# A change to a kernel

A Trainium2 kernel in Tile for eight cores. Each change is traced through the code before it is run; then its result is given, and at the end why.

## The inputs

From the reference program:

~~~python
kernel_name = 'mk_perceiver_d1_seqx_r2_7343de'
~~~

The reference program's inputs, by name, type and shape, before any split over the cores:

~~~text
x: bfloat16 [16, 64, 512]
ctx_1024: bfloat16 [16, 1601, 512]
L0_xattn_Wq: bfloat16 [512, 512]
L0_xattn_bq: bfloat16 [512]
L0_xattn_Wkv: bfloat16 [512, 1024]
L0_xattn_bkv: bfloat16 [1024]
L0_xattn_Wout: bfloat16 [512, 512]
L0_xattn_bout: bfloat16 [512]
L0_attn_Wq: bfloat16 [512, 512]
L0_attn_Wk: bfloat16 [512, 512]
L0_attn_Wv: bfloat16 [512, 512]
L0_attn_Wo: bfloat16 [512, 512]
L0_ffn_w1: bfloat16 [8, 2048, 512]
L0_ffn_w2: bfloat16 [8, 512, 1024]
L0_ffn_router_w: bfloat16 [8, 512]
~~~

## The kernel

This version passes the check below.

~~~python
import concourse.bass as bass
from concourse import mybir
from concourse.masks import make_identity
BF = mybir.dt.bfloat16
F32 = mybir.dt.float32
AF = mybir.ActivationFunctionType
ALU = mybir.AluOpType
AX = mybir.AxisListType
GROUPS = [list(range(8))]
SCALE = 32 ** -0.5
LC = 1601
NJ = 13
def input_shard_spec():
    a = ("core_a", "core_b", "hbm")
    return {
        "x": (a, None, None),
        "ctx_1024": (a, None, None),
        "L0_ffn_w1": (a, None, None),
        "L0_ffn_w2": (a, None, None),
    }
class K:
    pass
def setup(tc, ins, k):
    nc = tc.nc
    w = k.w
    k.x16 = [w.tile([64, 512], BF, name=f"x16_{b}") for b in range(2)]
    for b in range(2):
        nc.scalar.dma_start(out=k.x16[b][:], in_=ins["x"][b])
    k.wkv = w.tile([128, 4, 512, 2], BF, name="wkv")
    nc.sync.dma_start(
        out=k.wkv[:].rearrange("p k c two -> p k (c two)"),
        in_=ins["L0_xattn_Wkv"].rearrange("(k p) c -> p k c", p=128),
    )
    k.wq = w.tile([128, 4, 512], BF, name="wq")
    nc.sync.dma_start(out=k.wq[:], in_=ins["L0_xattn_Wq"].rearrange("(k p) c -> p k c", p=128))
    k.ctxT = []
    for b in range(2):
        row = []
        for c in range(4):
            n = 512 if c < 3 else 80
            row.append(k.cx.tile([128, 4, n], BF, name=f"ctxT{b}_{c}"))
        k.ctxT.append(row)
    def load_ctx(b):
        for c in range(4):
            t0, n = (c * 512, 512) if c < 3 else (LC - 80, 80)
            nc.sync.dma_start_transpose(out=k.ctxT[b][c][:], in_=ins["ctx_1024"][b, t0 : t0 + n, :])
    k.bk = w.tile([128, 4, 2], BF, name="bk")
    nc.scalar.dma_start(out=k.bk[:], in_=ins["L0_xattn_bkv"].rearrange("(g p two) -> p g two", p=128, two=2))
    k.bq = w.tile([1, 512], BF, name="bq")
    nc.scalar.dma_start(out=k.bq[:], in_=ins["L0_xattn_bq"].rearrange("(o c) -> o c", o=1))
    k.bout = w.tile([1, 512], BF, name="bout")
    nc.scalar.dma_start(out=k.bout[:], in_=ins["L0_xattn_bout"].rearrange("(o c) -> o c", o=1))
    k.bkvrow = w.tile([1, 1024], BF, name="bkvrow")
    nc.scalar.dma_start(out=k.bkvrow[:], in_=ins["L0_xattn_bkv"].rearrange("(o c) -> o c", o=1))
    k.rw = w.tile([8, 512], BF, name="rw")
    nc.scalar.dma_start(out=k.rw[:], in_=ins["L0_ffn_router_w"][:, :])
    load_ctx(0)
    k.wo = w.tile([128, 2, 2, 512], BF, name="wout")
    wsrc = ins["L0_xattn_Wout"].rearrange("(g p hh d) c -> g hh p d c", g=2, p=4, hh=2, d=32)
    for g in range(2):
        for hh in range(2):
            for p in range(4):
                nc.scalar.dma_start(out=k.wo[32 * p : 32 * p + 32, g, hh, :], in_=wsrc[g, hh, p])
    load_ctx(1)
    k.lin = {}
    for nm in ("Wq", "Wk", "Wv", "Wo"):
        t = w.tile([128, 4, 512], BF, name="lin" + nm)
        nc.sync.dma_start_transpose(out=t[:], in_=ins["L0_attn_" + nm][:, :])
        k.lin[nm] = t
    k.w1T = w.tile([128, 4, 2048], BF, name="w1T")
    for i in range(4):
        nc.sync.dma_start_transpose(
            out=k.w1T[:, :, i * 512 : (i + 1) * 512], in_=ins["L0_ffn_w1"][0, i * 512 : (i + 1) * 512, :]
        )
    k.w2T = w.tile([128, 8, 512], BF, name="w2T")
    nc.sync.dma_start_transpose(out=k.w2T[:], in_=ins["L0_ffn_w2"][0])
    k.ident = w.tile([128, 128], BF, name="ident")
    make_identity(nc, k.ident[:])
    k.id64 = w.tile([128, 64], BF, name="id64")
    nc.vector.tensor_add(k.id64[:], k.ident[:, 0:64], k.ident[:, 64:128])
    k.ones = w.tile([1, 128], BF, name="ones")
    nc.vector.memset(k.ones[:], 1.0)
    k.onecol = w.tile([128, 1], BF, name="onecol")
    nc.vector.memset(k.onecol[:], 1.0)
    k.hm = w.tile([128, 4], F32, name="hm")
    nc.vector.memset(k.hm[:], 0.0)
    for r in range(4):
        nc.vector.memset(k.hm[32 * r : 32 * r + 32, r : r + 1], 1.0)
    k.nhalf = w.tile([128, 1], F32, name="nhalf")
    nc.vector.memset(k.nhalf[:], -0.5)
    k.wv = w.tile([128, 4, 512], BF, name="wv")
    nc.gpsimd.tensor_copy(k.wv[:], k.wkv[:, :, :, 1])
    k.bk32 = w.tile([128, 4], F32, name="bk32")
    nc.vector.tensor_copy(k.bk32[:], k.bk[:, :, 0])
def layernorm(tc, k, src, out_bf, pool, tag):
    nc = tc.nc
    st = pool.tile([64, nc.vector.BN_STATS_DIM], F32, name="st_" + tag, tag="st")
    nc.vector.bn_stats(st[:], src)
    mv = pool.tile([64, nc.vector.BN_AGGR_DIM], F32, name="mv_" + tag, tag="mv")
    nc.vector.bn_aggr(mv[:], st[:])
    ve = pool.tile([64, 2], F32, name="ve_" + tag, tag="ve")
    nc.vector.tensor_scalar(ve[:, 0:1], mv[:, 1:2], 1e-5, None, op0=ALU.add)
    nc.gpsimd.tensor_tensor(ve[:, 1:2], ve[:, 0:1], k.nhalf[0:64, :], op=ALU.pow)
    nc.vector.tensor_scalar(out_bf, src, mv[:, 0:1], ve[:, 1:2], op0=ALU.subtract, op1=ALU.mult)
def transpose64(tc, k, src, dst, psum):
    nc = tc.nc
    tp = psum.tile([128, 4, 64], BF, name="tp", tag="c")
    for i in range(4):
        nc.tensor.transpose(tp[:, i, :], src[:, i * 128 : (i + 1) * 128], k.ident[0:64, 0:64])
    nc.vector.tensor_copy(dst, tp[:])
def queries(tc, k):
    nc = tc.nc
    k.xnT = k.w.tile([128, 4, 2, 64], BF, name="xn1T")
    for b in range(2):
        xn = k.t.tile([64, 512], BF, name="xn1", tag="xn")
        layernorm(tc, k, k.x16[b][:], xn[:], k.t, f"q{b}")
        transpose64(tc, k, xn, k.xnT[:, :, b, :], k.psM)
    k.QT = k.w.tile([128, 4, 2, 64], BF, name="QT")
    qp = k.psM.tile([128, 4, 128], F32, name="qp", tag="c")
    for g in range(4):
        for kt in range(4):
            nc.tensor.matmul(
                qp[:, g, :],
                lhsT=k.wq[:, kt, g * 128 : (g + 1) * 128],
                rhs=k.xnT[:, kt].rearrange("p b t -> p (b t)"),
                start=(kt == 0),
                stop=False,
            )
        nc.tensor.matmul(qp[:, g, :], lhsT=k.bq[:, g * 128 : (g + 1) * 128], rhs=k.ones[:], start=False, stop=True)
    nc.vector.tensor_copy(k.QT[:].rearrange("p g b t -> p g (b t)"), qp[:])
def residual_bias(tc, k):
    nc = tc.nc
    bvp = k.psM.tile([128, 4], F32, name="bvp", tag="c")
    bvperm = k.t.tile([1, 2, 2, 4, 32], BF, name="bvperm", tag="bvperm")
    nc.vector.tensor_copy(
        bvperm[:].rearrange("o g hh p d -> o g p hh d"),
        k.bkvrow[:].rearrange("o (g p hh d two) -> o g p hh d two", g=2, p=4, hh=2, two=2)[:, :, :, :, :, 1],
    ) if False else None
    src = k.bkvrow[:].rearrange("o (g p hh d two) -> o g p hh d two", g=2, p=4, hh=2, two=2)
    for g in range(2):
        for hh in range(2):
            nc.vector.tensor_copy(bvperm[:, g, hh], src[:, g, :, hh, :, 1])
    for g in range(2):
        for hh in range(2):
            i = g * 2 + hh
            nc.tensor.matmul(
                bvp[:, i : i + 1],
                lhsT=bvperm[:, g, hh].rearrange("o p d -> o (p d)"),
                rhs=k.ones[:, 0:1],
                start=True,
                stop=True,
            )
    bvc = k.w.tile([128, 4, 64], BF, name="bvc")
    nc.vector.tensor_copy(bvc[:], bvp[:].unsqueeze(2).to_broadcast([128, 4, 64]))
    rp = k.psM.tile([64, 512], F32, name="rp", tag="c")
    for i in range(4):
        nc.tensor.matmul(rp[:], lhsT=bvc[:, i, :], rhs=k.wo[:, i // 2, i % 2, :], start=(i == 0), stop=False)
    nc.tensor.matmul(rp[:], lhsT=k.ones[:, 0:64], rhs=k.bout[:], start=False, stop=True)
    k.xres = []
    for b in range(2):
        xr = k.w.tile([64, 512], F32, name=f"xres{b}")
        nc.vector.tensor_add(xr[:], rp[:], k.x16[b][:])
        k.xres.append(xr)
def attention(tc, k, b):
    nc = tc.nc
    KT, V = k.KT[b], k.V[b]
    O = k.psA.tile([128, 8, 33], F32, name=f"O{b}", tag="O")
    def kproj(c):
        src = k.ctxT[b][c]
        s0, n, t0 = (0, 512, c * 512) if c < 3 else (15, 65, 1536)
        for g in range(4):
            p = k.psM.tile([128, 512], F32, name="kp", tag="kv")
            for kt in range(4):
                nc.tensor.matmul(
                    p[:, 0:n],
                    lhsT=k.wkv[:, kt, g * 128 : (g + 1) * 128, 0],
                    rhs=src[:, kt, s0 : s0 + n],
                    start=(kt == 0),
                    stop=(kt == 3),
                )
            nc.vector.tensor_scalar(KT[:, g, t0 : t0 + n], p[:, 0:n], k.bk32[:, g : g + 1], None, op0=ALU.add)
    def vproj(jt):
        c = jt // 4
        s0, n = ((jt % 4) * 128, 128) if jt < 12 else (15, 65)
        src = k.ctxT[b][c]
        p = k.psM.tile([128, 512], F32, name="vp", tag="kv")
        for kt in range(4):
            nc.tensor.matmul(
                p[0:n, :], lhsT=src[:, kt, s0 : s0 + n], rhs=k.wv[:, kt, :], start=(kt == 0), stop=(kt == 3)
            )
        nc.vector.tensor_copy(V[0:n, jt, :, 0:32], p[0:n, :].rearrange("p (h d) -> p h d", d=32))
    def scores(u):
        jts = [2 * u, 2 * u + 1] if u < 6 else [12]
        n = 128 if u < 6 else 65
        m = len(jts)
        S = k.psA.tile([128, 4, 2, 4, 64], F32, name="S", tag="S")
        for ji, jt in enumerate(jts):
            for g in range(4):
                for r in range(4):
                    nc.tensor.matmul(
                        S[0:n, r, ji, g, :],
                        lhsT=KT[32 * r : 32 * r + 32, g, jt * 128 : jt * 128 + n],
                        rhs=k.QT[32 * r : 32 * r + 32, g, b, :],
                        start=True,
                        stop=True,
                    )
        P = k.pp.tile([128, 4, 2, 4, 64], BF, name="P", tag="P")
        nc.scalar.activation(P[0:n, :, 0:m], S[0:n, :, 0:m], AF.Exp, scale=SCALE)
        return P, jts, n
    def pv(P, jts, n):
        for ji, jt in enumerate(jts):
            for g in range(4):
                for r in range(4):
                    hh, p = r % 2, 2 * g + r // 2
                    nc.tensor.matmul(
                        O[64 * hh : 64 * hh + 64, p, :],
                        lhsT=P[0:n, r, ji, g, :],
                        rhs=V[0:n, jt, 4 * g + r, :],
                        start=(jt == 0 and g == 0 and r < 2),
                        stop=(jt == 12 and g == 3 and r >= 2),
                        skip_group_check=True,
                    )
    prev = None
    for c in range(4):
        kproj(c)
        for u in ((2 * c, 2 * c + 1) if c < 3 else (6,)):
            cur = scores(u)
            for jt in cur[1]:
                vproj(jt)
            if prev is not None:
                pv(*prev)
            prev = cur
    pv(*prev)
    ri = k.t.tile([128, 8], F32, name="ri", tag="ri")
    nc.vector.reciprocal(ri[:], O[:, :, 32])
    On = k.t.tile([128, 8, 32], BF, name="On", tag="On")
    nc.vector.tensor_tensor(On[:], O[:, :, 0:32], ri[:].unsqueeze(2).to_broadcast([128, 8, 32]), op=ALU.mult)
    return On
def featuremap(tc, k, src, dst, n, shape, tag):
    nc = tc.nc
    mn = k.t.tile(shape, F32, name="fm_mn" + tag, tag="fm_mn" + tag)
    nc.vector.tensor_scalar(mn[:], src, 0.0, None, op0=ALU.min)
    ex = k.t.tile(shape, F32, name="fm_ex" + tag, tag="fm_ex" + tag)
    nc.scalar.activation(ex[:], mn[:], AF.Exp)
    nc.vector.scalar_tensor_tensor(dst, src, 0.0, ex[:], op0=ALU.max, op1=ALU.add)
def chain(tc, k, b, On):
    nc = tc.nc
    ps = k.psM
    tp = ps.tile([128, 2, 128], BF, name="tpo", tag="c")
    for g in range(2):
        nc.tensor.transpose(tp[:, g, :], On[:, 4 * g : 4 * g + 4, :].rearrange("q p d -> q (p d)"), k.ident[:])
    OT = k.t.tile([128, 2, 128], BF, name="OT", tag="OT")
    nc.vector.tensor_copy(OT[:], tp[:])
    xp = ps.tile([64, 512], F32, name="xp", tag="c")
    for g in range(2):
        for hh in range(2):
            nc.tensor.matmul(
                xp[:],
                lhsT=OT[:, g, 64 * hh : 64 * hh + 64],
                rhs=k.wo[:, g, hh, :],
                start=(g == 0 and hh == 0),
                stop=(g == 1 and hh == 1),
            )
    x1 = k.t.tile([64, 512], F32, name="x1", tag="x1")
    nc.vector.tensor_add(x1[:], xp[:], k.xres[b][:])
    xn = k.t.tile([64, 512], BF, name="xn2", tag="xn")
    layernorm(tc, k, x1[:], xn[:], k.t, f"a{b}")
    xT = k.t.tile([128, 4, 64], BF, name="xn2T", tag="xnT")
    transpose64(tc, k, xn, xT[:], ps)
    kp = ps.tile([64, 512], F32, name="lkp", tag="kv")
    for kt in range(4):
        nc.tensor.matmul(kp[:], lhsT=xT[:, kt, :], rhs=k.lin["Wk"][:, kt, :], start=(kt == 0), stop=(kt == 3))
    kf = k.t.tile([64, 512], BF, name="kf", tag="kf")
    featuremap(tc, k, kp[:], kf[:], 64, [64, 512], "k")
    vp = ps.tile([64, 512], F32, name="lvp", tag="kv")
    for kt in range(4):
        nc.tensor.matmul(vp[:], lhsT=xT[:, kt, :], rhs=k.lin["Wv"][:, kt, :], start=(kt == 0), stop=(kt == 3))
    vb = k.t.tile([64, 512], BF, name="vb", tag="vb")
    nc.scalar.activation(vb[:], vp[:], AF.Copy)
    qp = ps.tile([128, 4, 64], F32, name="lqp", tag="c")
    for g in range(4):
        for kt in range(4):
            nc.tensor.matmul(
                qp[:, g, :],
                lhsT=k.lin["Wq"][:, kt, g * 128 : (g + 1) * 128],
                rhs=xT[:, kt, :],
                start=(kt == 0),
                stop=(kt == 3),
            )
    qf = k.t.tile([128, 4, 64], BF, name="qf", tag="qf")
    featuremap(tc, k, qp[:], qf[:], 128, [128, 4, 64], "q")
    kvp = ps.tile([128, 4, 4, 32], F32, name="kvp", tag="kv")
    ksp = ps.tile([128, 4], F32, name="ksp", tag="kv")
    for g in range(4):
        nc.tensor.matmul(
            kvp[:, g].rearrange("p h d -> p (h d)"),
            lhsT=kf[:, g * 128 : (g + 1) * 128],
            rhs=vb[:, g * 128 : (g + 1) * 128],
            start=True,
            stop=True,
        )
        nc.tensor.matmul(
            ksp[:, g : g + 1], lhsT=kf[:, g * 128 : (g + 1) * 128], rhs=k.onecol[0:64, :], start=True, stop=True
        )
    kvbd = k.t.tile([128, 4, 4, 32], BF, name="kvbd", tag="kvbd")
    hm = k.hm[:].unsqueeze(2).to_broadcast([128, 4, 32])
    for g in range(4):
        nc.vector.tensor_tensor(kvbd[:, g], kvp[:, g], hm, op=ALU.mult)
    ksbd = k.t.tile([128, 4, 4], BF, name="ksbd", tag="ksbd")
    nc.vector.tensor_tensor(
        ksbd[:],
        ksp[:].unsqueeze(2).to_broadcast([128, 4, 4]),
        k.hm[:].unsqueeze(1).to_broadcast([128, 4, 4]),
        op=ALU.mult,
    )
    npm = ps.tile([64, 512], F32, name="npm", tag="kv")
    dpm = ps.tile([64, 16], F32, name="dpm", tag="c")
    for g in range(4):
        nc.tensor.matmul(
            npm[:, g * 128 : (g + 1) * 128],
            lhsT=qf[:, g, :],
            rhs=kvbd[:, g].rearrange("p h d -> p (h d)"),
            start=True,
            stop=True,
        )
        nc.tensor.matmul(dpm[:, g * 4 : g * 4 + 4], lhsT=qf[:, g, :], rhs=ksbd[:, g, :], start=True, stop=True)
    rd = k.t.tile([64, 16], F32, name="rd", tag="rd")
    nc.vector.tensor_scalar(rd[:], dpm[:], 1e-6, None, op0=ALU.add)
    nc.vector.reciprocal(rd[:], rd[:])
    at = k.t.tile([64, 16, 32], BF, name="at", tag="at")
    nc.vector.tensor_tensor(
        at[:],
        npm[:].rearrange("p (h d) -> p h d", d=32),
        rd[:].unsqueeze(2).to_broadcast([64, 16, 32]),
        op=ALU.mult,
    )
    aT = k.t.tile([128, 4, 64], BF, name="aT", tag="xnT")
    transpose64(tc, k, at[:].rearrange("p h d -> p (h d)"), aT[:], ps)
    op = ps.tile([64, 512], F32, name="lop", tag="c")
    for kt in range(4):
        nc.tensor.matmul(op[:], lhsT=aT[:, kt, :], rhs=k.lin["Wo"][:, kt, :], start=(kt == 0), stop=(kt == 3))
    x2 = k.t.tile([64, 512], F32, name="x2", tag="x2")
    nc.vector.tensor_add(x2[:], op[:], x1[:])
    x2b = k.t.tile([64, 512], BF, name="x2b", tag="x2b")
    nc.gpsimd.tensor_copy(x2b[:], x2[:])
    x3 = k.t.tile([64, 512], BF, name="xn3", tag="xn")
    layernorm(tc, k, x2[:], x3[:], k.t, f"f{b}")
    pay = k.w.tile([128, 4, 64], BF, name=f"pay{b}")
    transpose64(tc, k, x3, pay[:], ps)
    xl = ps.tile([128, 256], F32, name="xl", tag="c")
    for hh in range(2):
        nc.tensor.matmul(
            xl[64 * hh : 64 * hh + 64, :],
            lhsT=k.ident[0:64, 0:64],
            rhs=x2b[:, hh * 256 : (hh + 1) * 256],
            start=True,
            stop=True,
        )
    k.x2l[b] = k.w.tile([128, 256], BF, name=f"x2l{b}")
    nc.vector.tensor_copy(k.x2l[b][:], xl[:])
    return pay
def allgather(tc, k, every, mine, pat):
    with tc.collective(replica_groups=GROUPS, shared_outs=[every], sems=1) as cc:
        (r,) = cc.sems
        inc = cc.remote_dma_broadcast_einops(every, mine, remote_sem=r, repeat=pat)
        cc.wait_inc(r, inc, acquire=[every])
def alltoall(tc, k, recv, send, pat):
    with tc.collective(replica_groups=GROUPS, shared_outs=[recv], sems=1) as cc:
        (r,) = cc.sems
        inc = cc.remote_dma_broadcast_einops(recv, send, remote_sem=r, rearrange=pat)
        cc.wait_inc(r, inc, acquire=[recv])
def router(tc, k, b, pay):
    nc = tc.nc
    gp = k.psM.tile([128, 8], F32, name="gp", tag="c")
    for hh in range(2):
        for kt in range(4):
            nc.tensor.matmul(
                gp[64 * hh : 64 * hh + 64, :],
                lhsT=pay[:, kt, :],
                rhs=k.rwT[:, kt, :],
                start=(kt == 0),
                stop=(kt == 3),
            )
    lg = k.t.tile([128, 8], F32, name="lg", tag="lg")
    nc.vector.tensor_copy(lg[:], gp[:])
    mx = k.t.tile([128, 8], F32, name="mx", tag="mx")
    nc.vector.max(mx[:], lg[:])
    sh = k.t.tile([128, 8], F32, name="sh", tag="sh")
    nc.vector.tensor_scalar(sh[:], lg[:], mx[:, 0:1], None, op0=ALU.subtract)
    ex = k.t.tile([128, 8], F32, name="rex", tag="rex")
    sm = k.t.tile([128, 1], F32, name="rsm", tag="rsm")
    nc.scalar.activation(ex[:], sh[:], AF.Exp, accum_out=sm[:])
    nc.vector.reciprocal(sm[:], sm[:])
    cb = k.t.tile([128, 8], F32, name="cb", tag="cb")
    nc.vector.scalar_tensor_tensor(cb[:], lg[:], mx[:, 1:2], ex[:], op0=ALU.is_ge, op1=ALU.mult)
    nc.vector.tensor_scalar(cb[:], cb[:], sm[:, 0:1], 0.5, op0=ALU.mult, op1=ALU.mult)
    D = k.w.tile([128, 8, 64], BF, name=f"D{b}")
    for e in range(8):
        nc.vector.tensor_scalar(D[:, e, :], k.id64[:], cb[:, e : e + 1], None, op0=ALU.mult)
    return D
def ffn(tc, k, b, every):
    nc = tc.nc
    y = k.fy.tile([128, 8, 512], BF, name="y", tag="y")
    for i in range(8):
        gp = k.psF.tile([128, 512], F32, name="gate", tag="g")
        up = k.psF.tile([128, 512], F32, name="up", tag="u")
        for dst, off in ((gp, 0), (up, 1024)):
            for kt in range(4):
                nc.tensor.matmul(
                    dst[:],
                    lhsT=k.w1T[:, kt, off + i * 128 : off + (i + 1) * 128],
                    rhs=every[:, :, kt, :],
                    start=(kt == 0),
                    stop=(kt == 3),
                )
        th = k.fy.tile([128, 512], BF, name="th", tag="th")
        nc.scalar.activation(th[:], gp[:], AF.Tanh, scale=0.5)
        sg = k.fy.tile([128, 512], F32, name="sg", tag="sg")
        nc.vector.scalar_tensor_tensor(sg[:], th[:], 1.0, gp[:], op0=ALU.add, op1=ALU.mult)
        nc.vector.tensor_tensor(y[:, i, :], sg[:], up[:], op=ALU.mult)
    send = k.fy.tile([128, 8, 256], BF, name="ysend", tag="ysend")
    for cp in range(4):
        o2 = k.psM.tile([128, 2, 256], F32, name="o2", tag="kv")
        for ci in range(2):
            c = cp * 2 + ci
            for kt in range(8):
                for hh in range(2):
                    nc.tensor.matmul(
                        o2[64 * hh : 64 * hh + 64, ci, :],
                        lhsT=y[:, kt, c * 64 : (c + 1) * 64],
                        rhs=k.w2T[:, kt, hh * 256 : (hh + 1) * 256],
                        start=(ci == 0 and kt == 0),
                        stop=(ci == 1 and kt == 7),
                        skip_group_check=True,
                    )
        if cp % 2 == 0:
            nc.vector.tensor_copy(send[:, cp * 2 : cp * 2 + 2, :], o2[:])
        else:
            nc.scalar.activation(send[:, cp * 2 : cp * 2 + 2, :], o2[:], AF.Copy)
    return send
def finish(tc, k, b, recv, D, out):
    nc = tc.nc
    fp = k.psM.tile([128, 256], F32, name="fp", tag="c")
    for e in range(8):
        for hh in range(2):
            h0 = 64 * hh
            nc.tensor.matmul(
                fp[h0 : h0 + 64, :],
                lhsT=D[h0 : h0 + 64, e, :],
                rhs=recv[h0 : h0 + 64, e, :],
                start=(e == 0),
                stop=(e == 7),
            )
    fin = k.fy.tile([128, 256], BF, name="fin", tag="fin")
    nc.vector.tensor_add(fin[:], fp[:], k.x2l[b][:])
    fe = k.fy.tile([128, 8, 256], BF, name="fe", tag="fe")
    allgather(tc, k, fe[:], fin[:], "R p f -> S p R f")
    ov = out.rearrange("(R b) t (hh f) -> b hh t R f", b=2, hh=2)
    for hh in range(2):
        eng = nc.sync if hh == 0 else nc.scalar
        eng.dma_start(out=ov[b, hh], in_=fe[64 * hh : 64 * hh + 64])
def kernel(tc, ins, outs):
    nc = tc.nc
    out = outs[0]
    k = K()
    with (
        tc.sbuf_pool(name="w", bufs=1) as w,
        tc.sbuf_pool(name="t", bufs=1) as t,
        tc.psum_pool(name="psM", bufs=1) as psM0,
    ):
        k.w, k.t = w, t
        class PS:
            def tile(self, shape, dt, name, tag):
                return psM0.tile(shape, dt, name=name, tag=tag, bufs=2 if tag == "kv" else 1)
        k.psM = PS()
        k.x2l = [None, None]
        every, D = [], []
        with (
            tc.sbuf_pool(name="cx", bufs=1) as cx,
            tc.psum_pool(name="psA", bufs=1) as psA,
            tc.sbuf_pool(name="pp", bufs=2) as pp,
        ):
            k.cx, k.psA, k.pp = cx, psA, pp
            setup(tc, ins, k)
            rp = k.psM.tile([128, 4, 8], BF, name="rwp", tag="c")
            for kt in range(4):
                nc.tensor.transpose(rp[:, kt, :], k.rw[:, kt * 128 : (kt + 1) * 128], k.ident[0:8, 0:8])
            k.rwT = w.tile([128, 4, 8], BF, name="rwT")
            nc.vector.tensor_copy(k.rwT[:], rp[:])
            queries(tc, k)
            residual_bias(tc, k)
            k.KT = [w.tile([128, 4, LC], BF, name=f"KT{b}") for b in range(2)]
            k.V = [w.tile([128, NJ, 16, 33], BF, name=f"V{b}") for b in range(2)]
            for b in range(2):
                nc.gpsimd.memset(k.V[b][:, :, :, 32], 1.0)
            for b in range(2):
                On = attention(tc, k, b)
                pay = chain(tc, k, b, On)
                ev = w.tile([128, 8, 4, 64], BF, name=f"every{b}")
                allgather(
                    tc, k, ev[:].rearrange("p R k t -> p R (k t)"), pay[:].rearrange("p k t -> p (k t)"), "R p f -> S p R f"
                )
                every.append(ev)
                D.append(router(tc, k, b, pay))
        with tc.psum_pool(name="psF", bufs=2) as psF, tc.sbuf_pool(name="fy", bufs=2) as fy:
            k.psF, k.fy = psF, fy
            for b in range(2):
                send = ffn(tc, k, b, every[b])
                recv = fy.tile([128, 8, 256], BF, name="yrecv", tag="yrecv")
                alltoall(tc, k, recv[:], send[:], "R p S f -> S p R f")
                finish(tc, k, b, recv, D[b], out)
~~~

## The check

Each version is built for the chip and then run in the instruction-level simulator with its race detector on. The run must end, and the outputs must be finite and agree with the reference within bounds. A version can fail by a data race, a semaphore race, a deadlock, NaN or inf, wrong values, a read of memory that it has not written, or a refusal by the build. The simulator fills memory that was never written with NaN and refuses most reads of bytes that still belong to an earlier tile. Tile gives a tile its slot at its first write; tiles of one tag take their slots in the order in which the code first writes them, while other ready work may be reordered; a deadlock over slots is found when the kernel is built. The race detector takes semaphore waits and drains, with what follows from them, as order. Queue order serves between TensorE's matmuls and transposes, except in the row-tile case below; on another engine it does not order a compute instruction's write after an earlier compute instruction's read, whatever the distance. It also counts as data races, when nothing orders them, two engines on one PSUM bank and 32-partition quadrant, reads included; two matmuls from different row tiles of one tiling mode into one bank and quadrant; and two Pool instructions in which different Q7 cores both read or both write the same 16 partitions, the cores being counted from each operand's start partition. A wait on an engine's compute instruction covers its earlier compute instructions. Most reads of SBUF or PSUM bytes last written under another tensor's name are refused, padding included.

## Change 1, to the kernel above

~~~diff
--- before.py
+++ after.py
@@ -1,6 +1,7 @@
+import ml_dtypes
+import numpy as np
 import concourse.bass as bass
 from concourse import mybir
-from concourse.masks import make_identity
 BF = mybir.dt.bfloat16
 F32 = mybir.dt.float32
 AF = mybir.ActivationFunctionType
@@ -10,6 +11,9 @@
 SCALE = 32 ** -0.5
 LC = 1601
 NJ = 13
+CAP = 256
+I16 = mybir.dt.int16
+I32 = mybir.dt.int32
 def input_shard_spec():
     a = ("core_a", "core_b", "hbm")
     return {
@@ -20,19 +24,29 @@
     }
 class K:
     pass
+def constants():
+    p = np.arange(128)
+    cols = {}
+    cols["ident"] = np.eye(128)
+    cols["id64"] = (p[:, None] % 64 == np.arange(64)[None, :]) * 1.0
+    cols["hm"] = (p[:, None] // 32 == np.arange(4)[None, :]) * 1.0
+    cols["tri"] = (p[:, None] < np.arange(128)[None, :] % 64) * 1.0
+    tok = np.zeros((128, 8, 2))
+    tok[:, :, 0] = p[:, None] % 64 + 1
+    tok[:, :, 1] = 64 * np.arange(8)[None, :]
+    cols["tok"] = tok.reshape(128, 16)
+    cols["ones"] = np.ones((128, 128))
+    where, off = {}, 0
+    for n, v in cols.items():
+        where[n] = (off, off + v.shape[1])
+        off += v.shape[1]
+    return np.concatenate(list(cols.values()), axis=1).astype(ml_dtypes.bfloat16), where
 def setup(tc, ins, k):
     nc = tc.nc
     w = k.w
-    k.x16 = [w.tile([64, 512], BF, name=f"x16_{b}") for b in range(2)]
-    for b in range(2):
-        nc.scalar.dma_start(out=k.x16[b][:], in_=ins["x"][b])
+    pid = nc.sync.partition_id()
     k.wkv = w.tile([128, 4, 512, 2], BF, name="wkv")
-    nc.sync.dma_start(
-        out=k.wkv[:].rearrange("p k c two -> p k (c two)"),
-        in_=ins["L0_xattn_Wkv"].rearrange("(k p) c -> p k c", p=128),
-    )
-    k.wq = w.tile([128, 4, 512], BF, name="wq")
-    nc.sync.dma_start(out=k.wq[:], in_=ins["L0_xattn_Wq"].rearrange("(k p) c -> p k c", p=128))
+    wkvs = ins["L0_xattn_Wkv"].rearrange("(k p) c -> p k c", p=128)
     k.ctxT = []
     for b in range(2):
         row = []
@@ -40,10 +54,30 @@
             n = 512 if c < 3 else 80
             row.append(k.cx.tile([128, 4, n], BF, name=f"ctxT{b}_{c}"))
         k.ctxT.append(row)
-    def load_ctx(b):
-        for c in range(4):
-            t0, n = (c * 512, 512) if c < 3 else (LC - 80, 80)
-            nc.sync.dma_start_transpose(out=k.ctxT[b][c][:], in_=ins["ctx_1024"][b, t0 : t0 + n, :])
+    def load_ctx(b, c):
+        t0, n = (c * 512, 512) if c < 3 else (LC - 80, 80)
+        nc.sync.dma_start_transpose(out=k.ctxT[b][c][:], in_=ins["ctx_1024"][b, t0 : t0 + n, :])
+    def load_wkv(g):
+        nc.sync.dma_start(
+            out=k.wkv[:, :, g * 128 : (g + 1) * 128, :].rearrange("p k c two -> p k (c two)"),
+            in_=wkvs[:, :, g * 256 : (g + 1) * 256],
+        )
+    load_wkv(0)
+    load_ctx(0, 0)
+    k.x16 = [w.tile([64, 512], BF, name=f"x16_{b}") for b in range(2)]
+    for b in range(2):
+        nc.scalar.dma_start(out=k.x16[b][:], in_=ins["x"][b])
+    for g in range(1, 4):
+        load_wkv(g)
+    table, where = constants()
+    cst_d = nc.inline_tensor(table, name="cst_table")
+    cst = w.tile([128, table.shape[1]], BF, name="cst")
+    nc.scalar.dma_start(out=cst[:], in_=cst_d[:, :])
+    def const(n):
+        return cst[:, where[n][0] : where[n][1]]
+    k.ident, k.id64, k.hm = const("ident"), const("id64"), const("hm")
+    k.tri, k.ones = const("tri"), const("ones")
+    k.tok = const("tok").rearrange("p (c two) -> p c two", two=2)
     k.bk = w.tile([128, 4, 2], BF, name="bk")
     nc.scalar.dma_start(out=k.bk[:], in_=ins["L0_xattn_bkv"].rearrange("(g p two) -> p g two", p=128, two=2))
     k.bq = w.tile([1, 512], BF, name="bq")
@@ -54,19 +88,28 @@
     nc.scalar.dma_start(out=k.bkvrow[:], in_=ins["L0_xattn_bkv"].rearrange("(o c) -> o c", o=1))
     k.rw = w.tile([8, 512], BF, name="rw")
     nc.scalar.dma_start(out=k.rw[:], in_=ins["L0_ffn_router_w"][:, :])
-    load_ctx(0)
+    k.wq = w.tile([128, 4, 512], BF, name="wq")
+    nc.sync.dma_start(out=k.wq[:], in_=ins["L0_xattn_Wq"].rearrange("(k p) c -> p k c", p=128))
+    eye_d = nc.inline_tensor(np.eye(8).astype(ml_dtypes.bfloat16), name="eye_table")
+    k.mine8 = w.tile([128, 8], BF, name="mine8")
+    nc.sync.dma_start(out=k.mine8[:], in_=eye_d[bass.ds(pid, 1), :].to_broadcast([128, 8]))
+    for c in range(1, 4):
+        load_ctx(0, c)
     k.wo = w.tile([128, 2, 2, 512], BF, name="wout")
     wsrc = ins["L0_xattn_Wout"].rearrange("(g p hh d) c -> g hh p d c", g=2, p=4, hh=2, d=32)
     for g in range(2):
         for hh in range(2):
             for p in range(4):
-                nc.scalar.dma_start(out=k.wo[32 * p : 32 * p + 32, g, hh, :], in_=wsrc[g, hh, p])
-    load_ctx(1)
+                nc.sync.dma_start(out=k.wo[32 * p : 32 * p + 32, g, hh, :], in_=wsrc[g, hh, p])
+    for c in range(2):
+        load_ctx(1, c)
     k.lin = {}
-    for nm in ("Wq", "Wk", "Wv", "Wo"):
+    for nm in ("Wk", "Wv", "Wq", "Wo"):
         t = w.tile([128, 4, 512], BF, name="lin" + nm)
         nc.sync.dma_start_transpose(out=t[:], in_=ins["L0_attn_" + nm][:, :])
         k.lin[nm] = t
+    for c in range(2, 4):
+        load_ctx(1, c)
     k.w1T = w.tile([128, 4, 2048], BF, name="w1T")
     for i in range(4):
         nc.sync.dma_start_transpose(
@@ -74,24 +117,17 @@
         )
     k.w2T = w.tile([128, 8, 512], BF, name="w2T")
     nc.sync.dma_start_transpose(out=k.w2T[:], in_=ins["L0_ffn_w2"][0])
-    k.ident = w.tile([128, 128], BF, name="ident")
-    make_identity(nc, k.ident[:])
-    k.id64 = w.tile([128, 64], BF, name="id64")
-    nc.vector.tensor_add(k.id64[:], k.ident[:, 0:64], k.ident[:, 64:128])
-    k.ones = w.tile([1, 128], BF, name="ones")
-    nc.vector.memset(k.ones[:], 1.0)
-    k.onecol = w.tile([128, 1], BF, name="onecol")
-    nc.vector.memset(k.onecol[:], 1.0)
-    k.hm = w.tile([128, 4], F32, name="hm")
-    nc.vector.memset(k.hm[:], 0.0)
-    for r in range(4):
-        nc.vector.memset(k.hm[32 * r : 32 * r + 32, r : r + 1], 1.0)
+    k.wv = w.tile([128, 4, 512], BF, name="wv")
+    for g in range(4):
+        nc.gpsimd.tensor_copy(k.wv[:, :, g * 128 : (g + 1) * 128], k.wkv[:, :, g * 128 : (g + 1) * 128, 1])
     k.nhalf = w.tile([128, 1], F32, name="nhalf")
-    nc.vector.memset(k.nhalf[:], -0.5)
-    k.wv = w.tile([128, 4, 512], BF, name="wv")
-    nc.gpsimd.tensor_copy(k.wv[:], k.wkv[:, :, :, 1])
+    nc.gpsimd.memset(k.nhalf[:], -0.5)
     k.bk32 = w.tile([128, 4], F32, name="bk32")
     nc.vector.tensor_copy(k.bk32[:], k.bk[:, :, 0])
+    for b in range(2):
+        nc.gpsimd.memset(k.V[b][:, :, :, 32], 1.0)
+    k.iota = w.tile([128, 513], I16, name="iota")
+    nc.gpsimd.iota(k.iota[:], pattern=[[1, 513]], base=0, channel_multiplier=0)
 def layernorm(tc, k, src, out_bf, pool, tag):
     nc = tc.nc
     st = pool.tile([64, nc.vector.BN_STATS_DIM], F32, name="st_" + tag, tag="st")
@@ -126,16 +162,12 @@
                 start=(kt == 0),
                 stop=False,
             )
-        nc.tensor.matmul(qp[:, g, :], lhsT=k.bq[:, g * 128 : (g + 1) * 128], rhs=k.ones[:], start=False, stop=True)
+        nc.tensor.matmul(qp[:, g, :], lhsT=k.bq[:, g * 128 : (g + 1) * 128], rhs=k.ones[0:1, :], start=False, stop=True)
     nc.vector.tensor_copy(k.QT[:].rearrange("p g b t -> p g (b t)"), qp[:])
 def residual_bias(tc, k):
     nc = tc.nc
     bvp = k.psM.tile([128, 4], F32, name="bvp", tag="c")
     bvperm = k.t.tile([1, 2, 2, 4, 32], BF, name="bvperm", tag="bvperm")
-    nc.vector.tensor_copy(
-        bvperm[:].rearrange("o g hh p d -> o g p hh d"),
-        k.bkvrow[:].rearrange("o (g p hh d two) -> o g p hh d two", g=2, p=4, hh=2, two=2)[:, :, :, :, :, 1],
-    ) if False else None
     src = k.bkvrow[:].rearrange("o (g p hh d two) -> o g p hh d two", g=2, p=4, hh=2, two=2)
     for g in range(2):
         for hh in range(2):
@@ -146,7 +178,7 @@
             nc.tensor.matmul(
                 bvp[:, i : i + 1],
                 lhsT=bvperm[:, g, hh].rearrange("o p d -> o (p d)"),
-                rhs=k.ones[:, 0:1],
+                rhs=k.ones[0:1, 0:1],
                 start=True,
                 stop=True,
             )
@@ -155,7 +187,7 @@
     rp = k.psM.tile([64, 512], F32, name="rp", tag="c")
     for i in range(4):
         nc.tensor.matmul(rp[:], lhsT=bvc[:, i, :], rhs=k.wo[:, i // 2, i % 2, :], start=(i == 0), stop=False)
-    nc.tensor.matmul(rp[:], lhsT=k.ones[:, 0:64], rhs=k.bout[:], start=False, stop=True)
+    nc.tensor.matmul(rp[:], lhsT=k.ones[0:1, 0:64], rhs=k.bout[:], start=False, stop=True)
     k.xres = []
     for b in range(2):
         xr = k.w.tile([64, 512], F32, name=f"xres{b}")
@@ -246,9 +278,10 @@
 def chain(tc, k, b, On):
     nc = tc.nc
     ps = k.psM
+    t2 = "c" if b == 0 else "kv"
     tp = ps.tile([128, 2, 128], BF, name="tpo", tag="c")
     for g in range(2):
-        nc.tensor.transpose(tp[:, g, :], On[:, 4 * g : 4 * g + 4, :].rearrange("q p d -> q (p d)"), k.ident[:])
+        nc.tensor.transpose(tp[:, g, :], On[:, 4 * g : 4 * g + 4, :].rearrange("q p d -> q (p d)"), k.ident)
     OT = k.t.tile([128, 2, 128], BF, name="OT", tag="OT")
     nc.vector.tensor_copy(OT[:], tp[:])
     xp = ps.tile([64, 512], F32, name="xp", tag="c")
@@ -267,12 +300,12 @@
     layernorm(tc, k, x1[:], xn[:], k.t, f"a{b}")
     xT = k.t.tile([128, 4, 64], BF, name="xn2T", tag="xnT")
     transpose64(tc, k, xn, xT[:], ps)
-    kp = ps.tile([64, 512], F32, name="lkp", tag="kv")
+    kp = ps.tile([64, 512], F32, name="lkp", tag=t2)
     for kt in range(4):
         nc.tensor.matmul(kp[:], lhsT=xT[:, kt, :], rhs=k.lin["Wk"][:, kt, :], start=(kt == 0), stop=(kt == 3))
     kf = k.t.tile([64, 512], BF, name="kf", tag="kf")
     featuremap(tc, k, kp[:], kf[:], 64, [64, 512], "k")
-    vp = ps.tile([64, 512], F32, name="lvp", tag="kv")
+    vp = ps.tile([64, 512], F32, name="lvp", tag=t2)
     for kt in range(4):
         nc.tensor.matmul(vp[:], lhsT=xT[:, kt, :], rhs=k.lin["Wv"][:, kt, :], start=(kt == 0), stop=(kt == 3))
     vb = k.t.tile([64, 512], BF, name="vb", tag="vb")
@@ -289,8 +322,19 @@
             )
     qf = k.t.tile([128, 4, 64], BF, name="qf", tag="qf")
     featuremap(tc, k, qp[:], qf[:], 128, [128, 4, 64], "q")
-    kvp = ps.tile([128, 4, 4, 32], F32, name="kvp", tag="kv")
-    ksp = ps.tile([128, 4], F32, name="ksp", tag="kv")
+    ksp = ps.tile([128, 4], F32, name="ksp", tag="c")
+    for g in range(4):
+        nc.tensor.matmul(
+            ksp[:, g : g + 1], lhsT=kf[:, g * 128 : (g + 1) * 128], rhs=k.ones[0:64, 0:1], start=True, stop=True
+        )
+    ksbd = k.t.tile([128, 4, 4], BF, name="ksbd", tag="ksbd")
+    nc.vector.tensor_tensor(
+        ksbd[:],
+        ksp[:].unsqueeze(2).to_broadcast([128, 4, 4]),
+        k.hm.unsqueeze(1).to_broadcast([128, 4, 4]),
+        op=ALU.mult,
+    )
+    kvp = ps.tile([128, 4, 4, 32], F32, name="kvp", tag=t2)
     for g in range(4):
         nc.tensor.matmul(
             kvp[:, g].rearrange("p h d -> p (h d)"),
@@ -299,22 +343,17 @@
             start=True,
             stop=True,
         )
-        nc.tensor.matmul(
-            ksp[:, g : g + 1], lhsT=kf[:, g * 128 : (g + 1) * 128], rhs=k.onecol[0:64, :], start=True, stop=True
-        )
     kvbd = k.t.tile([128, 4, 4, 32], BF, name="kvbd", tag="kvbd")
-    hm = k.hm[:].unsqueeze(2).to_broadcast([128, 4, 32])
+    hm = k.hm.unsqueeze(2).to_broadcast([128, 4, 32])
     for g in range(4):
         nc.vector.tensor_tensor(kvbd[:, g], kvp[:, g], hm, op=ALU.mult)
-    ksbd = k.t.tile([128, 4, 4], BF, name="ksbd", tag="ksbd")
-    nc.vector.tensor_tensor(
-        ksbd[:],
-        ksp[:].unsqueeze(2).to_broadcast([128, 4, 4]),
-        k.hm[:].unsqueeze(1).to_broadcast([128, 4, 4]),
-        op=ALU.mult,
-    )
-    npm = ps.tile([64, 512], F32, name="npm", tag="kv")
     dpm = ps.tile([64, 16], F32, name="dpm", tag="c")
+    for g in range(4):
+        nc.tensor.matmul(dpm[:, g * 4 : g * 4 + 4], lhsT=qf[:, g, :], rhs=ksbd[:, g, :], start=True, stop=True)
+    rd = k.t.tile([64, 16], F32, name="rd", tag="rd")
+    nc.vector.tensor_scalar(rd[:], dpm[:], 1e-6, None, op0=ALU.add)
+    nc.vector.reciprocal(rd[:], rd[:])
+    npm = ps.tile([64, 512], F32, name="npm", tag=t2)
     for g in range(4):
         nc.tensor.matmul(
             npm[:, g * 128 : (g + 1) * 128],
@@ -323,10 +362,6 @@
             start=True,
             stop=True,
         )
-        nc.tensor.matmul(dpm[:, g * 4 : g * 4 + 4], lhsT=qf[:, g, :], rhs=ksbd[:, g, :], start=True, stop=True)
-    rd = k.t.tile([64, 16], F32, name="rd", tag="rd")
-    nc.vector.tensor_scalar(rd[:], dpm[:], 1e-6, None, op0=ALU.add)
-    nc.vector.reciprocal(rd[:], rd[:])
     at = k.t.tile([64, 16, 32], BF, name="at", tag="at")
     nc.vector.tensor_tensor(
         at[:],
@@ -345,20 +380,26 @@
     nc.gpsimd.tensor_copy(x2b[:], x2[:])
     x3 = k.t.tile([64, 512], BF, name="xn3", tag="xn")
     layernorm(tc, k, x2[:], x3[:], k.t, f"f{b}")
-    pay = k.w.tile([128, 4, 64], BF, name=f"pay{b}")
-    transpose64(tc, k, x3, pay[:], ps)
-    xl = ps.tile([128, 256], F32, name="xl", tag="c")
-    for hh in range(2):
-        nc.tensor.matmul(
-            xl[64 * hh : 64 * hh + 64, :],
-            lhsT=k.ident[0:64, 0:64],
-            rhs=x2b[:, hh * 256 : (hh + 1) * 256],
-            start=True,
-            stop=True,
-        )
-    k.x2l[b] = k.w.tile([128, 256], BF, name=f"x2l{b}")
-    nc.vector.tensor_copy(k.x2l[b][:], xl[:])
-    return pay
+    x3T = k.t.tile([128, 4, 64], BF, name="xn3T", tag="xnT")
+    transpose64(tc, k, x3, x3T[:], ps)
+    pay = k.w.tile([128, 264], BF, name=f"pay{b}")
+    sel, ex, sm = router(tc, k, x3T, pay[:, 256:264])
+    for dst, src in ((pay[:, 0:256], x3), (None, x2b)):
+        xl = ps.tile([128, 256], F32, name="xl", tag="c")
+        for hh in range(2):
+            nc.tensor.matmul(
+                xl[64 * hh : 64 * hh + 64, :],
+                lhsT=k.ident[0:64, 0:64],
+                rhs=src[:, hh * 256 : (hh + 1) * 256],
+                start=True,
+                stop=True,
+            )
+        if dst is None:
+            k.x2l[b] = k.w.tile([128, 256], BF, name=f"x2l{b}")
+            nc.vector.tensor_copy(k.x2l[b][:], xl[:])
+        else:
+            nc.vector.tensor_copy(dst, xl[:])
+    return pay, (sel, ex, sm)
 def allgather(tc, k, every, mine, pat):
     with tc.collective(replica_groups=GROUPS, shared_outs=[every], sems=1) as cc:
         (r,) = cc.sems
@@ -369,14 +410,14 @@
         (r,) = cc.sems
         inc = cc.remote_dma_broadcast_einops(recv, send, remote_sem=r, rearrange=pat)
         cc.wait_inc(r, inc, acquire=[recv])
-def router(tc, k, b, pay):
+def router(tc, k, xT, sel):
     nc = tc.nc
     gp = k.psM.tile([128, 8], F32, name="gp", tag="c")
     for hh in range(2):
         for kt in range(4):
             nc.tensor.matmul(
                 gp[64 * hh : 64 * hh + 64, :],
-                lhsT=pay[:, kt, :],
+                lhsT=xT[:, kt, :],
                 rhs=k.rwT[:, kt, :],
                 start=(kt == 0),
                 stop=(kt == 3),
@@ -385,58 +426,146 @@
     nc.vector.tensor_copy(lg[:], gp[:])
     mx = k.t.tile([128, 8], F32, name="mx", tag="mx")
     nc.vector.max(mx[:], lg[:])
+    nc.vector.tensor_scalar(sel, lg[:], mx[:, 1:2], None, op0=ALU.is_ge)
     sh = k.t.tile([128, 8], F32, name="sh", tag="sh")
     nc.vector.tensor_scalar(sh[:], lg[:], mx[:, 0:1], None, op0=ALU.subtract)
     ex = k.t.tile([128, 8], F32, name="rex", tag="rex")
     sm = k.t.tile([128, 1], F32, name="rsm", tag="rsm")
     nc.scalar.activation(ex[:], sh[:], AF.Exp, accum_out=sm[:])
+    return sel, ex, sm
+def combine_weights(tc, k, b, route):
+    nc = tc.nc
+    sel, ex, sm = route
     nc.vector.reciprocal(sm[:], sm[:])
     cb = k.t.tile([128, 8], F32, name="cb", tag="cb")
-    nc.vector.scalar_tensor_tensor(cb[:], lg[:], mx[:, 1:2], ex[:], op0=ALU.is_ge, op1=ALU.mult)
+    nc.vector.tensor_tensor(cb[:], sel, ex[:], op=ALU.mult)
     nc.vector.tensor_scalar(cb[:], cb[:], sm[:, 0:1], 0.5, op0=ALU.mult, op1=ALU.mult)
     D = k.w.tile([128, 8, 64], BF, name=f"D{b}")
     for e in range(8):
-        nc.vector.tensor_scalar(D[:, e, :], k.id64[:], cb[:, e : e + 1], None, op0=ALU.mult)
+        nc.gpsimd.tensor_scalar(D[:, e, :], k.id64, cb[:, e : e + 1], None, op0=ALU.mult)
     return D
-def ffn(tc, k, b, every):
-    nc = tc.nc
-    y = k.fy.tile([128, 8, 512], BF, name="y", tag="y")
+def positions(tc, k, b, ev):
+    nc = tc.nc
+    f = k.f1
+    tmp = f.tile([128, 8, 8], BF, name="seltmp", tag="seltmp")
+    nc.vector.tensor_tensor(
+        tmp[:], ev[:, :, 256:264], k.mine8[:].unsqueeze(1).to_broadcast([128, 8, 8]), op=ALU.mult
+    )
+    mn = f.tile([128, 8], F32, name="mine", tag="mine")
+    nc.vector.tensor_reduce(mn[:], tmp[:], axis=AX.X, op=ALU.add)
+    mb = f.tile([128, 2, 8], BF, name="mineb", tag="mineb")
+    nc.vector.tensor_copy(mb[:, 0, :], mn[:])
+    inc = f.tile([128, 8], F32, name="minc", tag="minc")
+    nc.vector.tensor_tensor_scan(inc[:], k.ones[:, 0:8], mn[:], 0.0, op0=ALU.mult, op1=ALU.add)
+    nc.vector.tensor_tensor(mb[:, 1, :], inc[:], mn[:], op=ALU.subtract)
+    pp = k.psM.tile([128, 16], F32, name="posp", tag="c")
+    nc.tensor.matmul(pp[:, 0:8], lhsT=k.tri[0:64, :], rhs=mb[0:64, 0, :], start=True, stop=False)
+    nc.tensor.matmul(pp[:, 0:8], lhsT=k.ones[0:64, :], rhs=mb[0:64, 1, :], start=False, stop=True)
+    for j in range(2):
+        nc.tensor.matmul(pp[:, 8:16], lhsT=k.ones[0:64, :], rhs=mb[0:64, j, :], start=(j == 0), stop=(j == 1))
+    pos = f.tile([128, 8], F32, name="pos", tag="pos")
+    nc.vector.scalar_tensor_tensor(pos[:], mn[:], 4096.0, pp[:, 0:8], op0=ALU.mult, op1=ALU.add)
+    nc.vector.tensor_scalar(pos[:], pos[:], -4096.0, None, op0=ALU.add)
+    cnt = f.tile([1, 1], I32, name="cnt", tag="cnt")
+    nc.vector.tensor_copy(cnt[:], pp[0:1, 15:16])
+    return pos, cnt
+def expert(tc, k, b, ev, pos, s0):
+    nc = tc.nc
+    f = k.f2
+    oh = f.tile([128, 8, CAP], BF, name="oh", tag="oh")
+    for c in range(8):
+        nc.vector.tensor_scalar(
+            oh[:, c, :], k.iota[:, s0 : s0 + CAP], pos[:, c : c + 1], None, op0=ALU.is_equal
+        )
+    xs = k.f2.tile([128, 2, 2, CAP], BF, name="xs", tag="xs")
+    gx = [k.psF.tile([128, 2, CAP], F32, name=f"gx{dh}", tag="gu"[dh]) for dh in range(2)]
+    for dt in range(2):
+        for c in range(8):
+            for dh in range(2):
+                h0 = 64 * dh
+                nc.tensor.matmul(
+                    gx[dh][:, dt, :],
+                    lhsT=ev[h0 : h0 + 64, c, dt * 128 : (dt + 1) * 128],
+                    rhs=oh[h0 : h0 + 64, c, :],
+                    start=(c == 0),
+                    stop=(c == 7),
+                )
+    nc.vector.tensor_copy(xs[:, 0], gx[0][:])
+    nc.scalar.activation(xs[:, 1], gx[1][:], AF.Copy)
+    ns = CAP // 128
+    tp = k.psM.tile([128, ns, 2], F32, name="tokp", tag="c")
+    for st in range(ns):
+        for c in range(8):
+            nc.tensor.matmul(
+                tp[:, st, :],
+                lhsT=oh[0:64, c, st * 128 : (st + 1) * 128],
+                rhs=k.tok[0:64, c, :],
+                start=(c == 0),
+                stop=(c == 7),
+            )
+    tk = f.tile([128, ns], F32, name="tk", tag="tk")
+    nc.vector.tensor_reduce(tk[:], tp[:], axis=AX.X, op=ALU.add)
+    oht = f.tile([128, ns, 512], BF, name="oht", tag="oht", bufs=1)
+    for st in range(ns):
+        nc.vector.tensor_scalar(oht[:, st, :], k.iota[:, 1:513], tk[:, st : st + 1], None, op0=ALU.is_equal)
+    y = f.tile([128, 8, CAP], BF, name="y", tag="y")
     for i in range(8):
-        gp = k.psF.tile([128, 512], F32, name="gate", tag="g")
-        up = k.psF.tile([128, 512], F32, name="up", tag="u")
+        gp = k.psF.tile([128, CAP], F32, name="gate", tag="g")
+        up = k.psF.tile([128, CAP], F32, name="up", tag="u")
         for dst, off in ((gp, 0), (up, 1024)):
             for kt in range(4):
                 nc.tensor.matmul(
                     dst[:],
                     lhsT=k.w1T[:, kt, off + i * 128 : off + (i + 1) * 128],
-                    rhs=every[:, :, kt, :],
+                    rhs=xs[:, kt // 2, kt % 2, :],
                     start=(kt == 0),
                     stop=(kt == 3),
                 )
-        th = k.fy.tile([128, 512], BF, name="th", tag="th")
+        th = f.tile([128, CAP], BF, name="th", tag="th")
         nc.scalar.activation(th[:], gp[:], AF.Tanh, scale=0.5)
-        sg = k.fy.tile([128, 512], F32, name="sg", tag="sg")
+        sg = f.tile([128, CAP], F32, name="sg", tag="sg")
         nc.vector.scalar_tensor_tensor(sg[:], th[:], 1.0, gp[:], op0=ALU.add, op1=ALU.mult)
         nc.vector.tensor_tensor(y[:, i, :], sg[:], up[:], op=ALU.mult)
-    send = k.fy.tile([128, 8, 256], BF, name="ysend", tag="ysend")
+    yo = f.tile([128, ns, 512], BF, name="yo", tag="yo", bufs=1)
+    for st in range(ns):
+        o2 = k.psM.tile([128, 512], F32, name="o2", tag="kv")
+        for kt in range(8):
+            nc.tensor.matmul(
+                o2[:],
+                lhsT=y[:, kt, st * 128 : (st + 1) * 128],
+                rhs=k.w2T[:, kt, :],
+                start=(kt == 0),
+                stop=(kt == 7),
+            )
+        nc.vector.tensor_copy(yo[:, st, :], o2[:])
     for cp in range(4):
-        o2 = k.psM.tile([128, 2, 256], F32, name="o2", tag="kv")
+        z = k.psM.tile([128, 2, 256], F32, name="z", tag="kv")
         for ci in range(2):
             c = cp * 2 + ci
-            for kt in range(8):
+            for st in range(ns):
                 for hh in range(2):
                     nc.tensor.matmul(
-                        o2[64 * hh : 64 * hh + 64, ci, :],
-                        lhsT=y[:, kt, c * 64 : (c + 1) * 64],
-                        rhs=k.w2T[:, kt, hh * 256 : (hh + 1) * 256],
-                        start=(ci == 0 and kt == 0),
-                        stop=(ci == 1 and kt == 7),
-                        skip_group_check=True,
+                        z[64 * hh : 64 * hh + 64, ci, :],
+                        lhsT=oht[:, st, c * 64 : (c + 1) * 64],
+                        rhs=yo[:, st, hh * 256 : (hh + 1) * 256],
+                        start=(st == 0),
+                        stop=(st == ns - 1),
                     )
+        yield cp, z
+def ffn(tc, k, b, ev, pos, cnt):
+    nc = tc.nc
+    send = k.fy.tile([128, 8, 256], BF, name="ysend", tag="ysend", bufs=1)
+    for cp, z in expert(tc, k, b, ev, pos, 0):
         if cp % 2 == 0:
-            nc.vector.tensor_copy(send[:, cp * 2 : cp * 2 + 2, :], o2[:])
+            nc.vector.tensor_copy(send[:, cp * 2 : cp * 2 + 2, :], z[:])
         else:
-            nc.scalar.activation(send[:, cp * 2 : cp * 2 + 2, :], o2[:], AF.Copy)
+            nc.scalar.activation(send[:, cp * 2 : cp * 2 + 2, :], z[:], AF.Copy)
+    n = nc.values_load(cnt[0:1, 0:1], min_val=0, max_val=512)
+    with tc.If(n > CAP):
+        for cp, z in expert(tc, k, b, ev, pos, CAP):
+            nc.vector.tensor_tensor(
+                send[:, cp * 2 : cp * 2 + 2, :], z[:], send[:, cp * 2 : cp * 2 + 2, :], op=ALU.add
+            )
     return send
 def finish(tc, k, b, recv, D, out):
     nc = tc.nc
@@ -453,7 +582,7 @@
             )
     fin = k.fy.tile([128, 256], BF, name="fin", tag="fin")
     nc.vector.tensor_add(fin[:], fp[:], k.x2l[b][:])
-    fe = k.fy.tile([128, 8, 256], BF, name="fe", tag="fe")
+    fe = k.fy.tile([128, 8, 256], BF, name="fe", tag="fe", bufs=1)
     allgather(tc, k, fe[:], fin[:], "R p f -> S p R f")
     ov = out.rearrange("(R b) t (hh f) -> b hh t R f", b=2, hh=2)
     for hh in range(2):
@@ -474,7 +603,9 @@
                 return psM0.tile(shape, dt, name=name, tag=tag, bufs=2 if tag == "kv" else 1)
         k.psM = PS()
         k.x2l = [None, None]
-        every, D = [], []
+        k.KT = [w.tile([128, 4, LC], BF, name=f"KT{b}") for b in range(2)]
+        k.V = [w.tile([128, NJ, 16, 33], BF, name=f"V{b}") for b in range(2)]
+        evs, routes = [], []
         with (
             tc.sbuf_pool(name="cx", bufs=1) as cx,
             tc.psum_pool(name="psA", bufs=1) as psA,
@@ -489,23 +620,22 @@
             nc.vector.tensor_copy(k.rwT[:], rp[:])
             queries(tc, k)
             residual_bias(tc, k)
-            k.KT = [w.tile([128, 4, LC], BF, name=f"KT{b}") for b in range(2)]
-            k.V = [w.tile([128, NJ, 16, 33], BF, name=f"V{b}") for b in range(2)]
-            for b in range(2):
-                nc.gpsimd.memset(k.V[b][:, :, :, 32], 1.0)
             for b in range(2):
                 On = attention(tc, k, b)
-                pay = chain(tc, k, b, On)
-                ev = w.tile([128, 8, 4, 64], BF, name=f"every{b}")
-                allgather(
-                    tc, k, ev[:].rearrange("p R k t -> p R (k t)"), pay[:].rearrange("p k t -> p (k t)"), "R p f -> S p R f"
-                )
-                every.append(ev)
-                D.append(router(tc, k, b, pay))
-        with tc.psum_pool(name="psF", bufs=2) as psF, tc.sbuf_pool(name="fy", bufs=2) as fy:
-            k.psF, k.fy = psF, fy
+                pay, route = chain(tc, k, b, On)
+                ev = w.tile([128, 8, 264], BF, name=f"ev{b}")
+                allgather(tc, k, ev[:], pay[:], "R p f -> S p R f")
+                evs.append(ev)
+                routes.append(combine_weights(tc, k, b, route))
+        with (
+            tc.psum_pool(name="psF", bufs=2) as psF,
+            tc.sbuf_pool(name="fy", bufs=2) as fy,
+            tc.sbuf_pool(name="f1", bufs=2) as f1,
+        ):
+            k.psF, k.fy, k.f1, k.f2 = psF, fy, f1, fy
+            pc = [positions(tc, k, b, evs[b]) for b in range(2)]
             for b in range(2):
-                send = ffn(tc, k, b, every[b])
-                recv = fy.tile([128, 8, 256], BF, name="yrecv", tag="yrecv")
+                send = ffn(tc, k, b, evs[b], *pc[b])
+                recv = fy.tile([128, 8, 256], BF, name="yrecv", tag="yrecv", bufs=1)
                 alltoall(tc, k, recv[:], send[:], "R p S f -> S p R f")
-                finish(tc, k, b, recv, D[b], out)
+                finish(tc, k, b, recv, routes[b], out)
~~~

### Trace

1. The diff in order.
 - Imports, `CAP`, I16/I32, and `constants()`: a bf16 table of width 128+64+4+128+16+128 = 468.
 - Setup: `wkv` arrives in four pieces, `ctxT` loads are reordered, `wo` moves to the sync queue; `cst`, `mine8` and `iota` are new; `ident`, `id64`, `hm` and `ones` become slices of `cst`; the `V` memset and four `wv` copies sit here.
 - Queries and residual: `k.ones[0:1, ...]`.
 - Chain: `t2` is "c" for b=0 and "kv" for b=1; `ksp`/`ksbd` and `dpm`/`rd` move forward; `x3T` is new; `pay` is [128,264].
 - Router is split; `combine_weights` writes `D` on Pool.
 - `positions`, `expert` and `ffn` with `tc.If` replace the dense ffn.
 - `send`, `recv` and `fe` drop to one buffer; pool f1 is added.

2. Constants: does each reader meet written bytes under the right name? `cst` is filled whole by one DMA from `cst_d`. Offsets are ident 0, id64 128, hm 192, tri 196, tok 324, ones 340, ending at 468. Ranges are exact. `k.ones[0:1, :]` is [1,128], as the old tile was. `hm` is now bf16 with values 0 and 1, exact, and VectorE computes in fp32. `tok` holds at most 64 and 448, exact in bf16. `k.onecol[0:64, :]` becomes `k.ones[0:64, 0:1]`, the same shape and values.

3. `k.V` is read in setup: is it defined there? `k.KT` and `k.V` are now created before `setup`. The memset writes column 32 and `vproj` writes 0:32, so the bytes are disjoint. `wkv` piece g covers channels 128g..128g+127 from source columns 256g..256g+255; g=0 gives 0..255, g=3 gives 768..1023. All is covered. Every Pool operand starts at partition 0, so the cores match their partitions.

4. Transposing DMAs: do two streams appear? All `dma_start_transpose` calls remain on `nc.sync`; the scalar queue issues plain copies only. The Trainium skill's DMA page names corruption only between different transposing streams. Closed.

5. Chain with "c" at one slot for b=0: does any tile need two live at once? Order: tpo, xp, tp, lkp, lvp, lqp, ksp, kvp, dpm, npm, tp, lop, tp, gp, xl, xl. `lkp` is drained by featuremap into `kf` before `lvp`; `lvp` by the Copy; `ksp` by `ksbd` before `kvp`; `kvp` by the four `kvbd` products before `dpm`; `dpm` by `rd` before `npm`. Each reader needs only SBUF and the current tile. No cycle. For b=1, lkp, lvp, kvp and npm use two "kv" slots. Tag `xnT` runs xT, aT, x3T, each finished first.

6. Payload. `pay[64hh+t, f]` is `x3[t, hh*256+f]`, through identity matmuls, exact. Router writes columns 256:264 on all 128 partitions, since both halves of `gp` are computed. So all 264 columns are written before the gather, and `ev` is filled by eight sources.

7. Positions. `tmp` keeps this core's column; `mn[p,c]` is 0 or 1. The scan gives inclusive prefix counts; subtracting `mn` gives exclusive ones. `pp[:,0:8]` = earlier tokens in the chunk (tri) plus all in earlier chunks. c=0: the second term is 0; c=3: counts of chunks 0..2; c=7: chunks 0..6. `pp[:,15]` adds chunk 7 to that, the total. The second group's `start` clears the bank's bits, but the first group is already complete. All operands use rows 0:64, one row tile. `pos` of an unselected token is at most 511-4096, negative, never equal to an iota entry. Values stay exact: `mb` is at most 7.

8. Expert gather: do two row tiles meet in a bank? dh=0 uses rows 0..63 into `gx[0]`, tag g; dh=1 rows 64..127 into `gx[1]`, tag u. Each is 2·256·4 = 2048 bytes, one bank, so the row tiles write different banks. Within a bank dt=0 finishes at c=7 before dt=1 starts. `xs[:, dh, dt]` holds features dh*256+dt*128+i, and kt reads `xs[:, kt//2, kt%2]`: kt=3 is feature 384+i, matching `w1T`.

9. Scatter. An occupied slot gives 64c + t%64 + 1, in 1..512, compared with `iota[:, 1:513]`; an empty slot gives 0 and matches nothing. `oht` columns c*64.. name core c's tokens. In `z`, hh=0 and hh=1 write different quadrants; ci=1 starts after ci=0 has ended at st=1. Clearing bits leaves ci=0's data. The output layout equals the former `o2`.

10. The If. Slots 256..511 go to a second pass, adding one PSUM and one SBUF operand into `send`, legal on VectorE. 512 tokens with two of eight experts average 128, and the second pass runs whenever `n > CAP`, so either path should give the full sum. `send` is fully written by cp 0..3 beforehand. No collective stands in the block, so cores that branch differently cannot strand a peer. The generator runs inside the `with`. Tiles of its tags (oh 2 slots, oht and yo 1) reuse slots whose readers precede the block.

11. Single `recv` and `fe`: can a peer's b=1 write land before the local b=0 read? Both are named in `shared_outs`, and the collective sends ready signals that peers wait for, so reuse waits for the `fp` matmuls and output DMAs. b=1's needs depend only on b=0's, so no cycle across cores.

12. SBUF. w: wkv 8192, lin 16384, w1T 16384, w2T 8192, KT 25616, V 27456, ev 8448, wq, wo and wv 12288, xres 4096, remainder about 16 KB; near 143 KB. t is near 19.5 KB. The later fy is 41024 and f1 under 1 KB. The total is near 204,500 of about 212,800 bytes; the earlier phase with cx 25856 and pp 8192 is lower. Margin is about 8 KB. PSUM: 3+5, then 3+4 banks.

13. Legality. Pool's `tensor_scalar` for `D` touches only SBUF. `tensor_reduce` outputs are F32. The scan and scalar products start at partition 0, so no quadrant mismatch arises. `eye_d[bass.ds(pid, 1), :]` uses a sync register on the sync queue; a rank order equal to the expert order is what the all-to-all also assumes.

14. No fault stands. The riskiest new accesses are the register load with the conditional block and the two-row-tile gather. The gather is closed by `tag="gu"[dh]`; the block rests on `send` being complete before it. The forecast is a pass, with residual doubt over the If and partition id.

Verdict before the run: it passes the check (chance of passing: 77 in 100).

### Result

The version passed the check.

## Why change 1 passed

A near version deadlocked:

~~~text
concourse.bass_interp.DeadlockException: Deadlock detected!
Tile dpm_990 (needed by I-992, InstMatmult from kernel.py::359) is waiting for a slot of tag 'c' of pool 'psM' (bufs=1); all of that tag's slots are held by npm_989.
If the tiles on a line above must be live at the same time, raise bufs= for their tag or give some of them another tag.
Core 0, ins I-994, InstMatmult from kernel.py::359 deadlocked waiting for instruction I-992, InstMatmult from kernel.py::359 to start in instruction I-994
Core 0, ins I-996, InstMatmult from kernel.py::359 deadlocked waiting for instruction I-992, InstMatmult from kernel.py::359 to start in instruction I-996
[cut]
~~~

From that version to this one:

~~~diff
--- before.py
+++ after.py
@@ -323,6 +323,17 @@
     qf = k.t.tile([128, 4, 64], BF, name="qf", tag="qf")
     featuremap(tc, k, qp[:], qf[:], 128, [128, 4, 64], "q")
+    ksp = ps.tile([128, 4], F32, name="ksp", tag="c")
+    for g in range(4):
+        nc.tensor.matmul(
+            ksp[:, g : g + 1], lhsT=kf[:, g * 128 : (g + 1) * 128], rhs=k.ones[0:64, 0:1], start=True, stop=True
+        )
+    ksbd = k.t.tile([128, 4, 4], BF, name="ksbd", tag="ksbd")
+    nc.vector.tensor_tensor(
+        ksbd[:],
+        ksp[:].unsqueeze(2).to_broadcast([128, 4, 4]),
+        k.hm.unsqueeze(1).to_broadcast([128, 4, 4]),
+        op=ALU.mult,
+    )
     kvp = ps.tile([128, 4, 4, 32], F32, name="kvp", tag=t2)
-    ksp = ps.tile([128, 4], F32, name="ksp", tag=t2)
     for g in range(4):
         nc.tensor.matmul(
@@ -333,20 +344,15 @@
             stop=True,
         )
-        nc.tensor.matmul(
-            ksp[:, g : g + 1], lhsT=kf[:, g * 128 : (g + 1) * 128], rhs=k.ones[0:64, 0:1], start=True, stop=True
-        )
     kvbd = k.t.tile([128, 4, 4, 32], BF, name="kvbd", tag="kvbd")
     hm = k.hm.unsqueeze(2).to_broadcast([128, 4, 32])
     for g in range(4):
         nc.vector.tensor_tensor(kvbd[:, g], kvp[:, g], hm, op=ALU.mult)
-    ksbd = k.t.tile([128, 4, 4], BF, name="ksbd", tag="ksbd")
-    nc.vector.tensor_tensor(
-        ksbd[:],
-        ksp[:].unsqueeze(2).to_broadcast([128, 4, 4]),
-        k.hm.unsqueeze(1).to_broadcast([128, 4, 4]),
-        op=ALU.mult,
-    )
+    dpm = ps.tile([64, 16], F32, name="dpm", tag="c")
+    for g in range(4):
+        nc.tensor.matmul(dpm[:, g * 4 : g * 4 + 4], lhsT=qf[:, g, :], rhs=ksbd[:, g, :], start=True, stop=True)
+    rd = k.t.tile([64, 16], F32, name="rd", tag="rd")
+    nc.vector.tensor_scalar(rd[:], dpm[:], 1e-6, None, op0=ALU.add)
+    nc.vector.reciprocal(rd[:], rd[:])
     npm = ps.tile([64, 512], F32, name="npm", tag=t2)
-    dpm = ps.tile([64, 16], F32, name="dpm", tag="c")
     for g in range(4):
         nc.tensor.matmul(
@@ -357,8 +363,4 @@
             stop=True,
         )
-        nc.tensor.matmul(dpm[:, g * 4 : g * 4 + 4], lhsT=qf[:, g, :], rhs=ksbd[:, g, :], start=True, stop=True)
-    rd = k.t.tile([64, 16], F32, name="rd", tag="rd")
-    nc.vector.tensor_scalar(rd[:], dpm[:], 1e-6, None, op0=ALU.add)
-    nc.vector.reciprocal(rd[:], rd[:])
     at = k.t.tile([64, 16, 32], BF, name="at", tag="at")
     nc.vector.tensor_tensor(
~~~

The place most easily broken is the single PSUM slot of tag "c" in `chain`. For b=0 the line `t2 = "c" if b == 0 else "kv"` puts `lkp`, `lvp`, `kvp` and `npm` on that one slot, beside `lqp`, `ksp` and `dpm`. Two tiles of the tag must therefore never be live together.

The change keeps this by finishing each small tile first. `ksp` is filled and read into `ksbd` before `kvp` is written, and `kvp` is read into `kvbd` before `dpm`. `dpm` is read by `nc.vector.tensor_scalar(rd[:], dpm[:], 1e-6, ...)` before `npm` is written, and `npm` is read into `at` before the next "c" tile.

The near version wrote `npm` and `dpm` in one loop: the first matmul gave `npm` the slot, the next wrote `dpm`. `npm` could be released only after `at`, which needs `rd`, which needs `dpm`. The message says this: `dpm_990` waits for a slot of tag 'c' held by `npm_989`. Its `kvp`/`ksp` loop had the same interleaving on `t2`, but `kvbd` does not need `ksp`, so `kvp` could be released while `ksp` waited; that `npm` held the slot shows that both had been released.

The rule, one slot per first-written tile until its readers finish, comes from the check and the message.

On a chip. No chip run of this version is shown, and a pass in the simulator leaves that open.

The trace in hindsight. The forecast was right. Step 5 decided it: it lists the "c" tiles in order and names the reader that drains `lkp`, `lvp`, `ksp`, `kvp` and `dpm`; `dpm` drained before `npm` is the order the near version lacked.

Recounted: the table is 468 columns, each `gx` tile 2048 bytes, and `ev` for both batches 8448 bytes.

Step 11 rests on ready signals that the kernel's lines do not print, and step 13 on the order of `partition_id`. Step 10's second pass runs only if a core gets more than 256 tokens; the result does not show that any core did, so that arm's values are not run as far as printed. The pass settles that the pools fit, the build of `tc.If` and the rank order for these inputs.

To carry over. When PSUM tiles move onto a tag with one slot, list them in first-write order and check that each one's last reader needs no later tile of that tag, especially where one loop fills two tiles.
